# A change to a kernel

A Trainium2 kernel in raw Bass. Each change is traced through the code before it is run; then its result is given, and at the end why.

## The inputs

From the reference program:

~~~python
kernel_name = 'mk_seq_postln_d1_jaxref_r8_f2b1ae'
~~~

The reference program's inputs, by name, type and shape:

~~~text
L0_attn_hidden_states: float32 [2, 512, 512]
L0_attn_w_in: float32 [1284, 512]
L0_attn_conv_w: float32 [768, 4]
L0_attn_conv_b: float32 [768]
L0_attn_A_log: float32 [4]
L0_attn_D: float32 [4]
L0_attn_dt_bias: float32 [4]
L0_attn_w_out: float32 [512, 512]
L0_attn_ln1_w: float32 [512]
L0_attn_ln2_w: float32 [512]
L0_attn_gate_w: float32 [1792, 512]
L0_attn_up_w: float32 [1792, 512]
L0_attn_down_w: float32 [512, 1792]
L0_ffn_w_gate: float32 [1376, 512]
L0_ffn_w_up: float32 [1376, 512]
L0_ffn_w_down: float32 [512, 1376]
~~~

## The kernel

This version passes the check below. Parts that the changes do not touch are left out, as marked.

~~~python
from contextlib import ExitStack
import numpy as np
import concourse.bass as bass
from concourse import mybir
F32 = mybir.dt.float32
F32R = mybir.dt.float32r
BF16 = mybir.dt.bfloat16
FP8 = mybir.dt.float8e4
ALU = mybir.AluOpType
ACT = mybir.ActivationFunctionType
P = 128
NB, L, D = 2, 512, 512
KD = D // P
NC = L // P
NT = NB * NC
H = 4
NX = 2 + H
NZ = H
TAPS = 4
FM = 1792 // P
I = 1376
FF = -(-I // P)
NIN = (NX + NZ) // 2
EPS = 1e-5
RAW = 2 * KD * P
SCAN_ACT = 6
FILL = 8
NPRE = 11
def build_schedule():
    steps, loads = [], []
    def load(kind, *which):
        loads.append((kind, *which))
        return ("load", len(loads) - 1)
    def scan_parts(b):
        parts = []
        for r in range(NC + 2):
            state = [("state", b, r - 1)] if 1 <= r <= NC else []
            enter = [("chunk", b, r)] if r < NC else []
            norm = [("norm2", b, r - 2)] if r >= 2 else []
            decay = [("decay", b, r)] if r < NC else []
            if r + 1 < NC:
                decay.append(("until", b, r + 1))
            leave = [("outproj", b, r - 1)] if 1 <= r <= NC else []
            turn = [("turn2", b, r - 2)] if r >= 2 else []
            parts += [([], state + enter, norm), (decay, turn + leave, [])]
        return parts
# ... lines 47 to 50 left out
    parts = scan_parts(0)
    for j in range(NX + NZ):
        before, after, last = parts.pop(0) if j >= NX + NZ - 2 else ([], [], [])
        steps += before + [("inproj", 0, j)]
        if j in (0, 2):
            steps.append(load("in", 3 + j // 2))
        if j == 5:
            steps.append(("until", 0, 0))
        if 1 <= j <= NC:
            steps.append(("turn1", NC + j - 1))
        if 2 <= j < NX + 2:
            steps.append(("silu", 0, j - 2))
        if j in (5, 6):
            steps.append(load("out", j - 5))
        if j == NX + NZ - 2:
            steps.append(("dt", 1))
        if j == NX + NZ - 1:
            steps.append(("dtturn", 1))
        steps += after + [("conv", 0, j)] + last
        if j == 3:
            steps.append(("dtturn", 0))
    sums = [("sumgu", f) for f in range(FF)] + [("sumdn", p) for p in range(FF // 2 + 1)]
    later = scan_parts(1)
    for j in range(NX + NZ):
        before, after, last = parts.pop(0)
        if j >= NX + NZ - 2:
# ... lines 77 to 89 left out
    assert not parts
    for s in range(NX + NZ):
        before, after, last = later.pop(0)
        first, second = [("p1", s)], [("p2", s - 1)] if s >= 1 else []
        turned = [c for kind, *_, c in after if kind == "turn2"]
        if s == NX + NZ - 1:
            steps += before + after + first + [("thigh", NC - 1), ("tlow", NC - 1)] + second + [("gsplit", 0)]
        elif s == SCAN_ACT:
            steps += before + second + after + first + last
        else:
            steps += before + first
            for step in after:
                steps.append(step)
                if step[0] == "turn2":
                    steps.append(("thigh", step[2]))
            steps += second + [("tlow", c) for c in turned] + last
# ... lines 106 to 114 left out
    def ternary():
        which = tern.pop(0)
        halves = 1 if which == ("qdn", FF // 2) and FF % 2 else 2
        return [load(*which)], [("quant", which, i) for i in range(halves)]
# ... lines 119 to 162 left out
    between = [("ln1a", 0), ("ln1", 0), ("ln1a", 1), ("ln1", 1), ("ln1x", 0), ("ln1a", 2), ("ln1", 2), ("ln1x", 1),
               ("ln1t", 0), ("ln1a", 3), ("ln1", 3), ("ln1x", 2), ("ln1t", 1), ("ln1x", 3), ("ln1t", 2), ("ln1t", 3)]
# ... lines 165 to 169 left out
        between = between[2:]
# ... lines 171 to 177 left out
    between = [("ln1a", 4), ("ln1a", 5), ("ln1a", 6), ("ln1a", 7), ("ln1", 4), ("ln1", 5), ("ln1x", 4), ("ln1", 6),
               ("ln1x", 5), ("ln1t", 4), ("ln1", 7), ("ln1x", 6), ("ln1t", 5), ("ln1x", 7), ("ln1t", 6), ("ln1t", 7)]
    dn_wide = list(range(FF // 2 + 1))
    for b in range(NB):
        for f in range(FF):
            if b == 0:
                steps += between[:2]
                between = between[2:]
            steps.append(("ffn", b, f))
            if b == 0 and f in (1, 2, 3, 5, 7, 9):
                steps.append(("qcvdn", dn_wide.pop(0)))
            if f >= 1:
                steps.append(("inter", b, f - 1))
            if tern and f in (2, 4):
# ... lines 192 to 203 left out
SCHEDULE, LOADS = build_schedule()
RAW_SLOTS = 3
DN_EARLY = 9
GA_SLOTS = 3
A22_SLOTS = 3
ACT_SLOTS = 4
WARM_UP = 30
KEEP_WARM = {1: 11, 2: 8, 3: 9}
IN_ON_DVE = 2
INPROJ = [n for n, w in enumerate(LOADS) if w[0] == "in"]
SPLITS = [n for n, w in enumerate(LOADS) if w[0] in ("out", "dn")]
PRODUCTS = [s for s in SCHEDULE if s[0] in ("p1", "p2", "p3", "p4", "p5", "p6", "p7")]
def psum_jobs():
    a, b = [], []
    for s in SCHEDULE:
        kind, at = s[0], s[1:]
        if kind == "dt":
            a.append(("dt", *at))
        elif kind == "inproj":
            a.append(("in", *at))
        elif kind == "p1":
            (a if at[0] < NPRE else b).append(("al", *at))
        elif kind in ("p6", "p3"):
            a.append((kind, *at))
        elif kind == "p7":
            a.append(("p74", *at))
        elif kind == "p5":
            b.append((kind, *at))
        elif kind == "ffn":
            a += [("fg", *at), ("fu", *at)]
        elif kind in ("turn1", "ln1t", "scales", "dtturn"):
            b.append((kind, *at))
        elif kind == "chunk":
            b += [("xb", *at), ("cb", *at), ("seg", *at)] + ([("csb", *at)] if at[1] > 0 else [])
        elif kind == "state":
            b += ([("st", *at)] if at[1] < NC - 1 else []) + [("y", *at)]
        elif kind in ("outproj", "turn2", "ffndown"):
            b.append((kind, *at))
        elif kind == "down" and at[1] == 0:
            (a if at[0] else b).extend(("down", at[0], c) for c in range(NC))
    return a, b
JOBS_A, JOBS_B = psum_jobs()
JOB_A, JOB_B = {j: n for n, j in enumerate(JOBS_A)}, {j: n for n, j in enumerate(JOBS_B)}
BY_PRODUCTS = ("al", "p3", "p5", "p6", "p74")
DONE_A = [j for j in JOBS_A if j[0] not in BY_PRODUCTS]
DONE_B = [j for j in JOBS_B if j[0] not in BY_PRODUCTS]
def layer_kernel(nc, hidden, w_in, w_dt, conv_w, conv_b, a_log, d_skip, dt_bias, w_out, ln1_w, ln2_w,
                 w_gu, w_dn, f_gu, f_dn, out):
    with ExitStack() as ctx:
        def sb(name, shape, dt=F32, scope=ctx):
            return scope.enter_context(nc.sbuf_tensor(name, shape, dt))
        def sem(name):
            return ctx.enter_context(nc.semaphore(name))
        x = sb("x", [P, NT, D])
        xT_h = sb("xT_h", [P, KD, NB * L], F32R)
        xT_l = sb("xT_l", [P, KD, NB * L], F32R)
        raw = sb("raw", [P, RAW_SLOTS, RAW])
# ... lines 261 to 289 left out
        def overlay(*tiles):
            scope, end, made = ExitStack(), 0, []
            for name, offset, shape, dt in tiles:
                if offset > end:
                    sb(f"up_to_{name}", [P, (offset - end) // 4], F32, scope)
                made.append(sb(name, shape, dt, scope))
                end = offset + int(np.prod(shape[1:])) * {F32: 4, F32R: 4, BF16: 2, FP8: 1}[dt]
            scope.close()
            return made
# ... lines 299 to 319 left out
        dn_early, act_hl, dn_late = overlay(("dn_early", 0, [P, DN_EARLY, 2, D], F32R),
                                            ("act_hl", 94208, [P, ACT_SLOTS, 2, L], F32R),
                                            ("dn_late", 110592, [P, FM - DN_EARLY, 2, D], F32R))
# ... lines 323 to 327 left out
        psA = ctx.enter_context(nc.psum_tensor("psA", [P, 4, 512], F32))
        psB = ctx.enter_context(nc.psum_tensor("psB", [P, 4, 512], F32))
# ... lines 330 to 334 left out
        high_ready = sem("high_ready")
        low_ready = sem("low_ready")
# ... lines 337 to 353 left out
        xTh_ready = sem("xTh_ready")
# ... lines 355 to 369 left out
        acth_ready = sem("acth_ready")
        actl_ready = sem("actl_ready")
# ... lines 372 to 374 left out
        wsum_ready = sem("wsum_ready")
        gb_high = sem("gb_high")
        gb_low = sem("gb_low")
        a22_high = sem("a22_high")
        a22_low = sem("a22_low")
        t_ready = sem("t_ready")
        t_high = sem("t_high")
        t_low = sem("t_low")
        p_done = sem("p_done")
        e_ready = sem("e_ready")
        v_ready = sem("v_ready")
        c22_ready = sem("c22_ready")
        s12_ready = sem("s12_ready")
        c21_ready = sem("c21_ready")
        silu0_ready = sem("silu0_ready")
        qcv_ready = sem("qcv_ready")
        qdn_ready = sem("qdn_ready")
        sum_ready = sem("sum_ready")
        tern_ready = sem("tern_ready")
        bn_ready = sem("bn_ready")
        ln1_ready = sem("ln1_ready")
        inth_ready = sem("inth_ready")
        int_ready = sem("int_ready")
        out_ready = sem("out_ready")
# ... lines 399 to 401 left out
        def bank_a(job):
            return psA[:, JOB_A[job] % 4, :]
        def bank_b(job):
            return psB[:, JOB_B[job] % 4, :]
        def freed_a(job):
            return a_free[JOB_A[job] % 4], JOB_A[job] // 4 + 1
        def freed_b(job):
            return b_free[JOB_B[job] % 4], JOB_B[job] // 4 + 1
        def done_a(job):
            return a_done, DONE_A.index(job) + 1
        def done_b(job):
            return b_done, DONE_B.index(job) + 1
        def done_p(kind, f):
            return p_done, PRODUCTS.index((kind, f)) + 1
        def bank_of(job):
            return bank_a(job) if job in JOB_A else bank_b(job)
        def freed(job):
            return freed_a(job) if job in JOB_A else freed_b(job)
        def completed(job):
            return done_a(job) if job in JOB_A else done_b(job)
        def turned_b1(c):
            return bank_b(("turn2", 1, c)).rearrange("p (k q) -> p k q", k=KD)
        def heads(tile):
            return tile.rearrange("p (h q) -> p h q", h=H)
        def chunk(c):
            return slice(c * P, (c + 1) * P)
        def load_number(*load):
            return LOADS.index(load)
        def split_count(*load):
            return SPLITS.index(load_number(*load)) + 1
        def in_split(i):
            return (in_low_ready, i + 1) if i < IN_ON_DVE else (in_low_late, i + 1 - IN_ON_DVE)
        def dn_place(f):
            if f >= DN_EARLY:
                return dn_late, f - DN_EARLY
            return dn_early, (f + 6) % 8 if f < 8 else f
        def dn_tile(f):
            tile, slot = dn_place(f)
            return tile[:, slot, 0, :], tile[:, slot, 1, :]
        def dn_parts(p):
            (tile, slot), (other, _) = dn_place(2 * p), dn_place(2 * p + 1)
            if tile is other:
                return [(slice(0, RAW), tile[:, slot:slot + 2, 0, :], tile[:, slot:slot + 2, 1, :])]
            return [(slice(0, D), tile[:, slot:slot + 1, 0, :], tile[:, slot:slot + 1, 1, :]),
                    (slice(D, RAW), other[:, 0:1, 0, :], other[:, 0:1, 1, :])]
        def dn_place_free(p):
            if p == 0:
                return done_p("p2", FM - 1)
            if p == 1:
                return done_p("p5", FM - 1)
            return freed_a(("p74", FM - 1))
        def by_tile(columns):
            return columns.rearrange("p (t d) -> p t d", d=D)
        def raw_arrived(eng, n):
            eng.wait_ge(raw_loaded[n % RAW_SLOTS], 16 * (n // RAW_SLOTS + 1))
        def split_parts(n):
            kind, *at = LOADS[n]
            if kind == "in":
                return win_h[:, at[0], :], win_l[:, at[0], :]
            return wout_h[:, at[0], :], wout_l[:, at[0], :]
        def down_used(n):
            b, f = divmod(n, FM)
            if f == FM - 1:
                return completed(("down", b, NC - 1))
            return act_free, (FM - 1) * b + f + 1
        TERN = [n for n, w in enumerate(LOADS) if w[0] in ("qgu", "qdn")]
        SUMS = [n for n, w in enumerate(LOADS) if w[0] in ("sumgu", "sumdn")]
        TURNS = [s for s in SCHEDULE if s[0] in ("turn1", "ln1t") or s[:2] == ("turn2", 0)]
        NORMS = [s for s in SCHEDULE if s[0] in ("norm1", "outproj", "ln1", "ln2")]
        N_CONST = 16 * 6
        def norm_number(step):
            return NORMS.index(step)
        def tile_of(step):
            return step[1] if len(step) == 2 else NC * step[1] + step[2]
        def raw_used(n):
            kind, *at = LOADS[n]
            if kind in ("out", "dn"):
                return [(low_ready, SPLITS.index(n) + 1)]
            if kind == "in":
                return [in_split(INPROJ.index(n))]
            if kind == "ga":
                return [(ga_low, at[0] + 1)]
            if kind == "gb":
                return [(wsum_ready, 2 * at[0] + 2), (a22_low, at[0] + 1)]
            if n in TERN:
                return [(tern_ready, TERN.index(n) + 1)]
            return [(sum_ready, sum(sum_parts(m) for m in SUMS[:SUMS.index(n) + 1]))]
        def sum_parts(n):
            return 2 if LOADS[n][0] == "sumgu" else down_width(LOADS[n][1]) // D
        def down_width(p):
            return RAW if 2 * p + 1 < FF else D
        block = ctx.enter_context(nc.Block())
        @block.sync
        def _(sp):
            def load_x(t):
                sp.dma_start(x[:, t, :], hidden[t]).then_inc(x_loaded[t], 16)
# ... lines 498 to 509 left out
            for n, (kind, *at) in enumerate(LOADS):
# ... lines 511 to 514 left out
                wide = down_width(at[0]) if kind in ("sumdn", "qdn") else KD * P if kind == "ga" else RAW
                sp.dma_start(raw[:, n % RAW_SLOTS, 0:wide], src[:, 0:wide]).then_inc(raw_loaded[n % RAW_SLOTS], 16)
                if n == 1:
                    for t in range(NC, NT):
# ... lines 519 to 526 left out
        def _(pool):
            chain = [0]
            def link(ins):
                chain[0] += 1
                ins.then_inc(pool_chain, 1)
                pool.wait_ge(pool_chain, chain[0])
            def reciprocal_deviation(step, mean_square, factor):
                i = norm_number(step)
                link(nc.gpsimd.tensor_scalar(var[:, i:i + 1], mean_square, factor, EPS, ALU.mult, ALU.add))
                nc.gpsimd.tensor_tensor(rstd[:, i:i + 1], var[:, i:i + 1], minus_half[:], ALU.pow)\
                    .then_inc(rstd_ready, 1)
# ... lines 538 to 551 left out
            def prepare():
                pool.wait_ge(consts_loaded, N_CONST)
                pool.wait_ge(wdt_ready, 2)
                nc.gpsimd.tensor_tensor(wdt[:, :, H:2 * H], wdt_raw[:], wdt[:, :, 0:H].bitcast(F32), ALU.subtract)\
                    .then_inc(wdt_ready, 1)
                nc.gpsimd.tensor_tensor(heads(diag_d[:]), ident[:].unsqueeze(1).to_broadcast([P, H, P]),
                                        dskip_sb[:].unsqueeze(2).to_broadcast([P, H, P]), ALU.mult)\
                    .then_inc(diag_ready, 1)
            def low_part_of_input(n):
                high, low = split_parts(n)
                pool.wait_ge(in_high_ready, INPROJ.index(n) + 1)
                raw_arrived(pool, n)
                nc.gpsimd.tensor_tensor(low, raw[:, n % RAW_SLOTS, :], high.bitcast(F32), ALU.subtract)\
                    .then_inc(in_low_late, 1)
            def weight_sums(n):
                f = LOADS[n][1]
                raw_arrived(pool, n)
                if f == 0:
                    pool.wait_ge(*done_b(("outproj", NB - 1, NC - 1)))
                a11, a12, a21, a22_raw = (raw[:, n % RAW_SLOTS, 2 * P * i:2 * P * (i + 1)] for i in range(4))
                s3, s4, s2, s1 = (wsum[:, f % 2, 2 * P * i:2 * P * (i + 1)] for i in range(4))
                link(nc.gpsimd.tensor_tensor(s1, a21, a22_raw, ALU.add))
                nc.gpsimd.tensor_tensor(s2, s1, a11, ALU.subtract).then_inc(wsum_ready, 1)
                nc.gpsimd.tensor_tensor(s3, a11, a21, ALU.subtract)
                pool.wait_ge(wsum_ready, 2 * f + 1)
                nc.gpsimd.tensor_tensor(s4, a12, s2, ALU.subtract).then_inc(wsum_ready, 1)
            def low_parts_of_sums(f):
                for i, cols in enumerate((slice(RAW // 2, RAW), slice(0, RAW // 2))):
                    pool.wait_ge(gb_high, 2 * f + i + 1)
                    nc.gpsimd.tensor_tensor(beta[:, f % 2, 1, cols], wsum[:, f % 2, cols],
                                            beta[:, f % 2, 0, cols].bitcast(F32), ALU.subtract).then_inc(gb_low, 1)
            def up_to_query(t):
                b, c = t // NC, t % NC
                pool.wait_ge(dt_ready, b + 1)
                if t >= 1:
                    last = ((t - 1) // NC, (t - 1) % NC)
                    pool.wait_ge(*done_b(("csb" if last[1] > 0 else "seg", *last)))
                for to, part in ((until_h, adt_h), (until_l, adt_l)):
                    nc.gpsimd.tensor_tensor(
# ... lines 591 to 598 left out
            for step in SCHEDULE:
                kind, at = step[0], step[1:]
                if kind == "load" and LOADS[at[0]][0] == "out":
                    n = at[0]
                    high, low = split_parts(n)
                    pool.wait_ge(high_ready, SPLITS.index(n) + 1)
                    raw_arrived(pool, n)
                    nc.gpsimd.tensor_tensor(low, raw[:, n % RAW_SLOTS, :], high.bitcast(F32), ALU.subtract)\
                        .then_inc(low_ready, 1)
                elif kind == "load" and LOADS[at[0]][0] == "dn":
                    n = at[0]
                    pool.wait_ge(high_ready, SPLITS.index(n) + 1)
                    raw_arrived(pool, n)
                    for cols, high, low in dn_parts(LOADS[n][1]):
                        last = nc.gpsimd.tensor_tensor(low, by_tile(raw[:, n % RAW_SLOTS, cols]), high.bitcast(F32),
                                                       ALU.subtract)
                    last.then_inc(low_ready, 1)
                elif kind == "act":
                    b, f = at
                    n = FM * b + f
                    pool.wait_ge(acth_ready, n + 1)
                    high, low = act_hl[:, n % ACT_SLOTS, 0, :], act_hl[:, n % ACT_SLOTS, 1, :]
                    nc.gpsimd.tensor_tensor(low, act[:, f, b, :], high.bitcast(F32), ALU.subtract)\
                        .then_inc(actl_ready, 1)
                elif kind == "load" and LOADS[at[0]][0] == "gb":
                    weight_sums(at[0])
                elif kind == "gsplit":
                    low_parts_of_sums(at[0])
                elif kind == "norm1":
                    pool.wait_ge(sq_ready, at[0] + 1)
# ... lines 629 to 635 left out
                elif kind == "decay":
                    b, c = at
                    t = NC * b + c
                    if c < NC - 1:
# ... lines 640 to 642 left out
                        if i >= 1:
                            before = (b, c - 1) if c else (b - 1, NC - 2)
                            pool.wait_ge(*done_b(("st", *before)))
                        nc.gpsimd.tensor_tensor(heads(xs[:]), xnbn[:, 0:P].unsqueeze(1).to_broadcast([P, H, P]),
                                                wend[:, t % 2, :].unsqueeze(2).to_broadcast([P, H, P]), ALU.mult)\
# ... lines 648 to 669 left out
                elif kind == "inter":
# ... lines 671 to 674 left out
                    nc.gpsimd.tensor_tensor(int_l[:, f, :], prod_t[:, n % 2, :], int_h[:, f, :].bitcast(F32),
                                            ALU.subtract).then_inc(int_ready, 1)
        @block.scalar
        def _(s):
            def prepare():
                s.wait_ge(consts_loaded, N_CONST)
                s.wait_ge(wdt_ready, 1)
                nc.scalar.activation(wdt[:, :, 0:H], wdt_raw[:], ACT.Copy).then_inc(wdt_ready, 1)
                nc.scalar.activation(aneg[:], alog_sb[:], ACT.Exp).then_inc(aexp_ready, 1)
            sums = 0
            for step in SCHEDULE:
                kind, at = step[0], step[1:]
                if kind == "load" and LOADS[at[0]][0] in ("in", "out"):
# ... lines 688 to 690 left out
                    nc.scalar.activation(high, raw[:, n % RAW_SLOTS, :], ACT.Copy)\
                        .then_inc(in_high_ready if n in INPROJ else high_ready, 1)
                elif kind == "load" and LOADS[at[0]][0] == "dn":
                    n = at[0]
                    raw_arrived(s, n)
                    s.wait_ge(*dn_place_free(LOADS[n][1]))
                    for cols, high, _ in dn_parts(LOADS[n][1]):
                        last = nc.scalar.activation(high, by_tile(raw[:, n % RAW_SLOTS, cols]), ACT.Copy)
                    last.then_inc(high_ready, 1)
                elif kind == "load" and LOADS[at[0]][0] in ("sumgu", "sumdn"):
                    n = at[0]
                    what, f = LOADS[n]
                    raw_arrived(s, n)
                    if what == "sumgu":
                        parts = [(slice(0, RAW // 2), f), (slice(RAW // 2, RAW), FF + f)]
# ... lines 706 to 749 left out
                elif kind == "thigh":
                    c = at[0]
                    s.wait_ge(t_ready, 2 * c + 1)
                    nc.scalar.activation(tT_h[:, 0:2, :, chunk(c)], t_f[:, 0:2], ACT.Copy).then_inc(t_high, 1)
                    s.wait_ge(t_ready, 2 * c + 2)
                    nc.scalar.activation(xT_h[:, 0:2, chunk(NC + c)], t_f[:, 3], ACT.Copy)
                    nc.scalar.activation(xT_h[:, 2:4, chunk(NC + c)], turned_b1(c)[:, 2:4, :], ACT.Copy)
                    nc.scalar.activation(tT_h[:, 2, :, chunk(c)], t_f[:, 2], ACT.Copy).then_inc(t_high, 1)
                elif kind in ("turn1", "ln1t") or step[:2] == ("turn2", 0):
                    t = tile_of(step)
                    s.wait_ge(*done_b(step))
                    if kind == "turn2":
                        nc.scalar.activation(xT_f[:, :, chunk(t)], bank_b(step).rearrange("p (k q) -> p k q", k=KD),
                                             ACT.Copy)
                    nc.scalar.activation(xT_h[:, :, chunk(t)], bank_b(step).rearrange("p (k q) -> p k q", k=KD),
                                         ACT.Copy).then_inc(xTh_ready, 1)
                elif kind == "dt":
                    b = at[0]
                    s.wait_ge(*done_a(("dt", b)))
                    nc.scalar.activation(nrm[0:2 * H, b, :], bank_a(("dt", b))[0:2 * H, :], ACT.Copy)\
                        .then_inc(freed_a(("dt", b))[0], 1)
                elif kind == "dtturn":
# ... lines 772 to 790 left out
                elif kind == "chunk":
# ... lines 792 to 801 left out
                    if c > 0:
# ... lines 803 to 806 left out
                        s.wait_ge(gend_ready, (NC - 1) * b + c)
                        nc.scalar.activation(ecs[:], bank_b(job), ACT.Exp).then_inc(freed_b(job)[0], 1)
                elif kind == "state":
                    t = tile_of(step)
                    s.wait_ge(*freed_b(("y", *at)))
                    if t >= 1:
                        s.wait_ge(sq_ready, NT + t)
                    nc.scalar.activation(yt_h[:], yt[:], ACT.Copy).then_inc(yth_done, 1)
                elif kind == "outproj":
                    t = tile_of(step)
# ... lines 817 to 819 left out
                elif kind == "p1":
# ... lines 821 to 824 left out
                    if f == SCAN_ACT:
                        s.wait_ge(*freed_b(("y", 1, NC - 1)))
                    nc.scalar.activation(act[:, f, 1, :], bank_of(("al", f)), ACT.Copy).then_inc(e_ready, 1)
                elif kind == "p2":
                    f = at[0]
# ... lines 830 to 840 left out
                elif kind == "act":
# ... lines 842 to 844 left out
                    if n >= ACT_SLOTS:
                        s.wait_ge(*down_used(n - ACT_SLOTS))
                    else:
                        s.wait_ge(*done_p("p3", FM - 2 + n // 2))
                    nc.scalar.activation(act_hl[:, n % ACT_SLOTS, 0, :], act[:, f, b, :], ACT.Copy)\
                        .then_inc(acth_ready, 1)
                elif kind == "qcv":
                    f = at[0]
                    s.wait_ge(tern_ready, [LOADS[n] for n in TERN].index(("qgu", f)) + 1)
                    s.wait_ge(actl_ready, FM + f + 1)
                    nc.scalar.activation(q_gu[:, f, :], q8[:, f, :], ACT.Copy).then_inc(qcv_ready, 1)
                elif kind == "qcvdn":
                    p = at[0]
                    s.wait_ge(*completed(("down", NB - 1, NC - 1)))
                    s.wait_ge(tern_ready, [LOADS[n] for n in TERN].index(("qdn", p)) + 1)
                    nc.scalar.activation(q_dn[:, 2 * p:2 * p + down_width(p) // D, :],
                                         by_tile(q8[:, p, 0:down_width(p)]), ACT.Copy).then_inc(qdn_ready, 1)
                elif kind == "ffn":
                    b, f = at
# ... lines 864 to 866 left out
                    if n >= 2:
                        s.wait_ge(*freed_a(("fu", (n - 2) // FF, (n - 2) % FF)))
                    nc.scalar.activation(gate_t[:, n % 2, :], bank_a(job), ACT.Copy).then_inc(freed_a(job)[0], 1)
                elif kind == "inter":
                    b, f = at
                    n = FF * b + f
                    s.wait_ge(*freed_a(("fu", b, f)))
                    nc.scalar.activation(int_h[:, f, :], prod_t[:, n % 2, :], ACT.Copy).then_inc(inth_ready, 1)
        @block.vector
        def _(v):
            chain = [0]
            def link(ins):
                chain[0] += 1
                ins.then_inc(dve_chain, 1)
                v.wait_ge(dve_chain, chain[0])
            def turned(step):
                n = TURNS.index(step)
                t = tile_of(step)
                v.wait_ge(xTh_ready, n + 1)
                nc.vector.tensor_tensor(xT_l[:, :, chunk(t)], bank_b(step).rearrange("p (k q) -> p k q", k=KD),
                                        xT_h[:, :, chunk(t)].bitcast(F32), ALU.subtract)\
                    .then_inc(freed_b(step)[0], 1)
            def statistics(t, i):
                link(nc.vector.bn_stats(bn6[:, i % 2, :], x[:, t, :]))
                nc.vector.bn_aggr(mv[:, i, :], bn6[:, i % 2, :]).then_inc(bn_ready, 1)
            for step in SCHEDULE:
# ... lines 893 to 900 left out
                                                   scalar=rstd[:, norm_number(step):norm_number(step) + 1],
                                                   in1=ln1_sb[:], op0=ALU.mult, op1=ALU.mult).then_inc(nrm_ready, 1)
                elif kind == "turn2" and at[0] == 1:
                    c = at[1]
                    b12, b22 = turned_b1(c)[:, 0:2, :], turned_b1(c)[:, 2:4, :]
                    v.wait_ge(*done_b(step))
                    link(nc.vector.tensor_tensor(t_f[:, 0], b12, xT_f[:, 0:2, chunk(c)], ALU.subtract))
                    nc.vector.tensor_tensor(t_f[:, 1], b22, t_f[:, 0], ALU.subtract).then_inc(t_ready, 1)
                    v.wait_ge(t_ready, 2 * c + 1)
                    nc.vector.tensor_tensor(t_f[:, 3], t_f[:, 1], xT_f[:, 0:2, chunk(c)], ALU.subtract)
                    nc.vector.tensor_tensor(t_f[:, 2], xT_f[:, 2:4, chunk(c)], t_f[:, 1], ALU.subtract)\
                        .then_inc(t_ready, 1)
                elif kind == "tlow":
                    c = at[0]
                    v.wait_ge(t_high, 2 * c + 1)
                    nc.vector.tensor_tensor(tT_l[:, 0:2, :, chunk(c)], t_f[:, 0:2],
                                            tT_h[:, 0:2, :, chunk(c)].bitcast(F32), ALU.subtract).then_inc(t_low, 1)
                    v.wait_ge(t_high, 2 * c + 2)
                    nc.vector.tensor_tensor(xT_l[:, 0:2, chunk(NC + c)], t_f[:, 3],
# ... lines 920 to 924 left out
                    nc.vector.tensor_tensor(tT_l[:, 2, :, chunk(c)], t_f[:, 2],
                                            tT_h[:, 2, :, chunk(c)].bitcast(F32), ALU.subtract).then_inc(t_low, 1)
                elif kind == "load" and LOADS[at[0]][0] == "ga":
                    n = at[0]
# ... lines 929 to 944 left out
                elif kind == "load" and at[0] in INPROJ[:IN_ON_DVE]:
                    n = at[0]
                    high, low = split_parts(n)
                    v.wait_ge(in_high_ready, INPROJ.index(n) + 1)
                    raw_arrived(v, n)
                    nc.vector.tensor_tensor(low, raw[:, n % RAW_SLOTS, :], high.bitcast(F32), ALU.subtract)\
# ... lines 951 to 1012 left out
                elif kind == "state":
# ... lines 1014 to 1036 left out
                    v.wait_ge(yth_done, t + 1)
                    nc.vector.tensor_tensor(yt_l[:], yt[:], yt_h[:].bitcast(F32), ALU.subtract).then_inc(y_ready, 1)
                elif kind == "outproj":
                    t = tile_of(step)
                    v.wait_ge(*done_b(step))
                    before = ("dtturn", t) if t < 2 else ("turn2", (t - 2) // NC, (t - 2) % NC)
                    v.wait_ge(*done_b(before))
                    nc.vector.tensor_tensor(nrm[:, t % 2, :], bank_b(step), x[:, t, :], ALU.add)\
                        .then_inc(freed_b(step)[0], 1)
# ... lines 1046 to 1060 left out
                elif kind == "p5":
                    f = at[0]
                    v.wait_ge(*done_p("p5", f))
                    v.wait_ge(*freed_a(("p6", f)))
                    nc.vector.tensor_tensor(v_t[:], bank_b(("p5", f)), u_t[:, f % 2, :], ALU.add).then_inc(v_ready, 1)
                elif kind == "p7":
                    f = at[0]
# ... lines 1068 to 1101 left out
                    v.wait_ge(*freed_b(step))
                    link(nc.vector.tensor_scalar(scl[:, 3:6], scl[:, 0:3], 1.0 / (I * D), None, ALU.mult))
                    link(nc.vector.tensor_scalar(scl[:, 6:9], scl[:, 3:6], EPS, 0.5, ALU.add, ALU.mult))
                    link(nc.vector.tensor_scalar(scl[:, 9:12], scl[:, 6:9], -1.0, None, ALU.mult))
                    link(nc.vector.tensor_tensor(scl[:, 12:13], scl[:, 3:4], scl[:, 4:5], ALU.mult))
                    link(nc.vector.tensor_tensor(scl[:, 13:14], scl[:, 12:13], scl[:, 5:6], ALU.mult))
                elif kind == "quant":
                    (what, f), half = at
                    n = LOADS.index((what, f))
                    cols = slice(half * D, (half + 1) * D)
                    w = half if what == "qgu" else 2
                    raw_arrived(v, n)
                    if n == TERN[0]:
                        v.wait_ge(*done_b(("turn2", NB - 1, NC - 1)))
                    if what == "qdn":
                        v.wait_ge(qcv_ready, f + 1)
# ... lines 1118 to 1122 left out
                    if half == 1 or down_width(f) == D and what == "qdn":
                        last.then_inc(tern_ready, 1)
                elif kind == "ln1a":
                    t = at[0]
# ... lines 1127 to 1159 left out
                elif kind == "ln2":
# ... lines 1161 to 1163 left out
                    nc.vector.tensor_scalar(x[:, t, :], x[:, t, :], mv[:, NT + t, 0:1], rstd[:, i:i + 1],
                                            ALU.subtract, ALU.mult).then_inc(out_ready, 1)
        @block.tensor
        def _(pe):
            def open_a(job):
                if JOB_A[job] >= 4:
                    pe.wait_ge(a_free[JOB_A[job] % 4], JOB_A[job] // 4)
                return bank_a(job)
            def open_b(job):
                if JOB_B[job] >= 4:
                    pe.wait_ge(b_free[JOB_B[job] % 4], JOB_B[job] // 4)
                return bank_b(job)
            def split_product(ps, parts, low_weights):
                for i, (sh, _, mh, ml) in enumerate(parts):
                    nc.tensor.matmul(ps, sh, mh, start=i == 0, stop=False)
                    nc.tensor.matmul(ps, sh, ml, start=False, stop=False)
                if low_weights:
                    pe.wait_ge(*low_weights)
                for i, (_, sl, mh, _) in enumerate(parts):
                    done = nc.tensor.matmul(ps, sl, mh, start=False, stop=i == len(parts) - 1)
                return done
# ... lines 1185 to 1197 left out
            def moving_x(b, k):
                return xT_h[:, k:k + 2, b * L:(b + 1) * L], xT_l[:, k:k + 2, b * L:(b + 1) * L]
            def moving_t(i):
                return tT_h[:, i], tT_l[:, i]
            def sum_weights(f, i):
                return beta[:, f % 2, :, 2 * P * i:2 * P * (i + 1)]
            def turn(step, tile):
                ps = open_b(step)
                for k in range(KD):
                    done = nc.tensor.transpose(ps[:, chunk(k)], tile[:, chunk(k)], ident[:])
                done.then_inc(b_done, 1)
            def seq(tile, k, b):
                return tile[:, k, b * L:(b + 1) * L]
            pe.wait_ge(consts_ready, 1)
            def keep_warm(n):
                for _ in range(n):
                    nc.tensor.transpose(psA[:, 3, 0:P], ident[:], ident[:])
            keep_warm(WARM_UP)
            for step in SCHEDULE:
# ... lines 1217 to 1293 left out
                elif kind == "outproj":
                    t = tile_of(step)
                    pe.wait_ge(y_ready, t + 1)
                    pe.wait_ge(low_ready, split_count("out", 1))
                    ps = open_b(step)
                    w = [slice(D * (h % 2), D * (h % 2) + D) for h in range(H)]
                    split_product(ps, [(yt_h[:, chunk(h)], yt_l[:, chunk(h)], wout_h[:, h // 2, w[h]],
                                        wout_l[:, h // 2, w[h]]) for h in range(H)], None).then_inc(b_done, 1)
                elif kind == "p1":
                    f = at[0]
                    if f == 0:
                        for c in range(NC):
                            pe.wait_ge(*freed_b(("turn2", 0, c)))
                    pe.wait_ge(ga_high, f + 1)
                    ps = open_a(("al", f)) if f < NPRE else open_b(("al", f))
# ... lines 1309 to 1332 left out
                    pe.wait_ge(a22_low, f + 1)
                    pe.wait_ge(c22_ready, f + 1)
                    product(bank_a(("p74", f)), a22[:, f % A22_SLOTS], moving_t(2), False, None)
                elif kind == "down":
                    b, f = at
                    n = FM * b + f
                    pe.wait_ge(high_ready, split_count("dn", f // 2))
                    pe.wait_ge(actl_ready, n + 1)
                    high, low = dn_tile(f)
                    act_high = [act_hl[:, n % ACT_SLOTS, 0, chunk(c)] for c in range(NC)]
                    act_low = [act_hl[:, n % ACT_SLOTS, 1, chunk(c)] for c in range(NC)]
                    for c in range(NC):
                        job = ("down", b, c)
                        ps = bank_of(job) if f else open_a(job) if b else open_b(job)
                        nc.tensor.matmul(ps, act_high[c], high, start=f == 0, stop=False)
                        if c == 0:
                            pe.wait_ge(low_ready, split_count("dn", f // 2))
                        nc.tensor.matmul(ps, act_high[c], low, start=False, stop=False)
                        last = nc.tensor.matmul(ps, act_low[c], high, start=False, stop=f == FM - 1)
                        if f == FM - 1:
                            last.then_inc(a_done if b else b_done, 1)
                        elif c == NC - 1:
                            last.then_inc(act_free, 1)
                elif kind == "scales":
                    for used in raw_used(SUMS[-1]):
# ... lines 1358 to 1383 left out
def _columns(w, per):
    n_out, n_in = w.shape
    a = w.reshape(n_out // (per * P), per * P, n_in // P, P)
    return np.ascontiguousarray(a.transpose(0, 3, 2, 1)).reshape(n_out // (per * P), P, -1)
def _gate_up(gate, up):
    return np.ascontiguousarray(np.concatenate([_columns(gate, 1), _columns(up, 1)], axis=2))
def _down(w):
    n_out, n_in = w.shape
    a = w.T.reshape(n_in // (2 * P), 2, P, n_out)
    return np.ascontiguousarray(a.transpose(0, 2, 1, 3)).reshape(n_in // (2 * P), P, 2 * n_out)
def kernel(**inputs):
# ... lines 1395 to 1400 left out
    def padded(w, axis, tiles):
        pad = [(0, 0), (0, 0)]
        pad[axis] = (0, tiles * P - w.shape[axis])
        return np.pad(w, pad)
# ... lines 1405 to 1423 left out
    args = [nc.dram_tensor(f"in_{k}", v.shape, mybir.dt.from_np(v.dtype), kind="ExternalInput").ap()
            for k, v in arrays.items()]
    out = nc.dram_tensor("out", (NT, P, D), F32, kind="ExternalOutput").ap()
# ... lines 1427 to 1430 left out
~~~

## The check

Each version is built for the chip and then run in the instruction-level simulator with its race detector on. The run must end, and the outputs must be finite and agree with the reference within bounds. A version can fail by a data race, a semaphore race, a deadlock, NaN or inf, wrong values, a read of memory that it has not written, or a refusal by the build. The simulator fills memory that was never written with NaN and refuses most reads of bytes that still belong to an earlier tile.

## Change 1, to the kernel above

~~~diff
--- before.py
+++ after.py
@@ -54,7 +54,7 @@
         steps += before + [("inproj", 0, j)]
         if j in (0, 2):
             steps.append(load("in", 3 + j // 2))
-        if j == 5:
+        if j == 6:
             steps.append(("until", 0, 0))
         if 1 <= j <= NC:
             steps.append(("turn1", NC + j - 1))
@@ -67,7 +67,7 @@
         if j == NX + NZ - 1:
             steps.append(("dtturn", 1))
         steps += after + [("conv", 0, j)] + last
-        if j == 3:
+        if j == 5:
             steps.append(("dtturn", 0))
     sums = [("sumgu", f) for f in range(FF)] + [("sumdn", p) for p in range(FF // 2 + 1)]
     later = scan_parts(1)
@@ -93,9 +93,14 @@
         first, second = [("p1", s)], [("p2", s - 1)] if s >= 1 else []
         turned = [c for kind, *_, c in after if kind == "turn2"]
         if s == NX + NZ - 1:
-            steps += before + after + first + [("thigh", NC - 1), ("tlow", NC - 1)] + second + [("gsplit", 0)]
+            steps += before + first + after + [("thigh", NC - 1), ("tlow", NC - 1)] + second + [("gsplit", 0)]
         elif s == SCAN_ACT:
             steps += before + second + after + first + last
+        elif s == 0:
+            steps += before + after + first + last
+        elif turned and s < NX + NZ - 3:
+            steps += before + first + [("turn2", 1, *turned), ("thigh", *turned)] + second
+            steps += [step for step in after if step[0] != "turn2"] + [("tlow", *turned)] + last
         else:
             steps += before + first
             for step in after:
@@ -181,8 +186,9 @@
     for b in range(NB):
         for f in range(FF):
             if b == 0:
-                steps += between[:2]
-                between = between[2:]
+                now = 4 if f == 0 else 2
+                steps += between[:now]
+                between = between[now:]
             steps.append(("ffn", b, f))
             if b == 0 and f in (1, 2, 3, 5, 7, 9):
                 steps.append(("qcvdn", dn_wide.pop(0)))
@@ -211,7 +217,7 @@
 KEEP_WARM = {1: 11, 2: 8, 3: 9}
 IN_ON_DVE = 2
 INPROJ = [n for n, w in enumerate(LOADS) if w[0] == "in"]
-SPLITS = [n for n, w in enumerate(LOADS) if w[0] in ("out", "dn")]
+SPLITS = [n for n, w in enumerate(LOADS) if w[0] == "out"]
 PRODUCTS = [s for s in SCHEDULE if s[0] in ("p1", "p2", "p3", "p4", "p5", "p6", "p7")]
 def psum_jobs():
     a, b = [], []
@@ -378,6 +384,7 @@
         a22_high = sem("a22_high")
         a22_low = sem("a22_low")
         t_ready = sem("t_ready")
+        xTf_ready = sem("xTf_ready")
         t_high = sem("t_high")
         t_low = sem("t_low")
         p_done = sem("p_done")
@@ -389,6 +396,8 @@
         silu0_ready = sem("silu0_ready")
         qcv_ready = sem("qcv_ready")
         qdn_ready = sem("qdn_ready")
+        dnh_ready = sem("dnh_ready")
+        dnl_ready = sem("dnl_ready")
         sum_ready = sem("sum_ready")
         tern_ready = sem("tern_ready")
         bn_ready = sem("bn_ready")
@@ -475,8 +484,10 @@
             return step[1] if len(step) == 2 else NC * step[1] + step[2]
         def raw_used(n):
             kind, *at = LOADS[n]
-            if kind in ("out", "dn"):
+            if kind == "out":
                 return [(low_ready, SPLITS.index(n) + 1)]
+            if kind == "dn":
+                return [(dnl_ready, at[0] + 1)]
             if kind == "in":
                 return [in_split(INPROJ.index(n))]
             if kind == "ga":
@@ -605,21 +616,6 @@
                     raw_arrived(pool, n)
                     nc.gpsimd.tensor_tensor(low, raw[:, n % RAW_SLOTS, :], high.bitcast(F32), ALU.subtract)\
                         .then_inc(low_ready, 1)
-                elif kind == "load" and LOADS[at[0]][0] == "dn":
-                    n = at[0]
-                    pool.wait_ge(high_ready, SPLITS.index(n) + 1)
-                    raw_arrived(pool, n)
-                    for cols, high, low in dn_parts(LOADS[n][1]):
-                        last = nc.gpsimd.tensor_tensor(low, by_tile(raw[:, n % RAW_SLOTS, cols]), high.bitcast(F32),
-                                                       ALU.subtract)
-                    last.then_inc(low_ready, 1)
-                elif kind == "act":
-                    b, f = at
-                    n = FM * b + f
-                    pool.wait_ge(acth_ready, n + 1)
-                    high, low = act_hl[:, n % ACT_SLOTS, 0, :], act_hl[:, n % ACT_SLOTS, 1, :]
-                    nc.gpsimd.tensor_tensor(low, act[:, f, b, :], high.bitcast(F32), ALU.subtract)\
-                        .then_inc(actl_ready, 1)
                 elif kind == "load" and LOADS[at[0]][0] == "gb":
                     weight_sums(at[0])
                 elif kind == "gsplit":
@@ -696,7 +692,7 @@
                     s.wait_ge(*dn_place_free(LOADS[n][1]))
                     for cols, high, _ in dn_parts(LOADS[n][1]):
                         last = nc.scalar.activation(high, by_tile(raw[:, n % RAW_SLOTS, cols]), ACT.Copy)
-                    last.then_inc(high_ready, 1)
+                    last.then_inc(dnh_ready, 1)
                 elif kind == "load" and LOADS[at[0]][0] in ("sumgu", "sumdn"):
                     n = at[0]
                     what, f = LOADS[n]
@@ -758,11 +754,11 @@
                 elif kind in ("turn1", "ln1t") or step[:2] == ("turn2", 0):
                     t = tile_of(step)
                     s.wait_ge(*done_b(step))
+                    nc.scalar.activation(xT_h[:, :, chunk(t)], bank_b(step).rearrange("p (k q) -> p k q", k=KD),
+                                         ACT.Copy).then_inc(xTh_ready, 1)
                     if kind == "turn2":
                         nc.scalar.activation(xT_f[:, :, chunk(t)], bank_b(step).rearrange("p (k q) -> p k q", k=KD),
-                                             ACT.Copy)
-                    nc.scalar.activation(xT_h[:, :, chunk(t)], bank_b(step).rearrange("p (k q) -> p k q", k=KD),
-                                         ACT.Copy).then_inc(xTh_ready, 1)
+                                             ACT.Copy).then_inc(xTf_ready, 1)
                 elif kind == "dt":
                     b = at[0]
                     s.wait_ge(*done_a(("dt", b)))
@@ -904,6 +900,7 @@
                     c = at[1]
                     b12, b22 = turned_b1(c)[:, 0:2, :], turned_b1(c)[:, 2:4, :]
                     v.wait_ge(*done_b(step))
+                    v.wait_ge(xTf_ready, c + 1)
                     link(nc.vector.tensor_tensor(t_f[:, 0], b12, xT_f[:, 0:2, chunk(c)], ALU.subtract))
                     nc.vector.tensor_tensor(t_f[:, 1], b22, t_f[:, 0], ALU.subtract).then_inc(t_ready, 1)
                     v.wait_ge(t_ready, 2 * c + 1)
@@ -1105,6 +1102,21 @@
                     link(nc.vector.tensor_scalar(scl[:, 9:12], scl[:, 6:9], -1.0, None, ALU.mult))
                     link(nc.vector.tensor_tensor(scl[:, 12:13], scl[:, 3:4], scl[:, 4:5], ALU.mult))
                     link(nc.vector.tensor_tensor(scl[:, 13:14], scl[:, 12:13], scl[:, 5:6], ALU.mult))
+                elif kind == "load" and LOADS[at[0]][0] == "dn":
+                    n = at[0]
+                    v.wait_ge(dnh_ready, LOADS[n][1] + 1)
+                    raw_arrived(v, n)
+                    for cols, high, low in dn_parts(LOADS[n][1]):
+                        last = nc.vector.tensor_tensor(low, by_tile(raw[:, n % RAW_SLOTS, cols]), high.bitcast(F32),
+                                                       ALU.subtract)
+                    last.then_inc(dnl_ready, 1)
+                elif kind == "act":
+                    b, f = at
+                    n = FM * b + f
+                    v.wait_ge(acth_ready, n + 1)
+                    high, low = act_hl[:, n % ACT_SLOTS, 0, :], act_hl[:, n % ACT_SLOTS, 1, :]
+                    nc.vector.tensor_tensor(low, act[:, f, b, :], high.bitcast(F32), ALU.subtract)\
+                        .then_inc(actl_ready, 1)
                 elif kind == "quant":
                     (what, f), half = at
                     n = LOADS.index((what, f))
@@ -1336,7 +1348,7 @@
                 elif kind == "down":
                     b, f = at
                     n = FM * b + f
-                    pe.wait_ge(high_ready, split_count("dn", f // 2))
+                    pe.wait_ge(dnh_ready, f // 2 + 1)
                     pe.wait_ge(actl_ready, n + 1)
                     high, low = dn_tile(f)
                     act_high = [act_hl[:, n % ACT_SLOTS, 0, chunk(c)] for c in range(NC)]
@@ -1346,7 +1358,7 @@
                         ps = bank_of(job) if f else open_a(job) if b else open_b(job)
                         nc.tensor.matmul(ps, act_high[c], high, start=f == 0, stop=False)
                         if c == 0:
-                            pe.wait_ge(low_ready, split_count("dn", f // 2))
+                            pe.wait_ge(dnl_ready, f // 2 + 1)
                         nc.tensor.matmul(ps, act_high[c], low, start=False, stop=False)
                         last = nc.tensor.matmul(ps, act_low[c], high, start=False, stop=f == FM - 1)
                         if f == FM - 1:
~~~

### Trace

1. Hunks in order.
   - `until` for (0,0) moves from j=5 to j=6, and `dtturn 0` from after conv 3 to after conv 5.
   - The p1/p2 phase reorders `p1`, `p2`, `turn2`, `thigh` and `tlow` for s=0, 3, 5 and 9.
   - At f=0 of batch 0, four `between` entries are issued instead of two.
   - `SPLITS` loses `dn`. New semaphores are `xTf_ready`, `dnh_ready` and `dnl_ready`, and `raw_used` for `dn` becomes `dnl_ready`.
   - The low parts of `dn` and `act` move from GpSimd to VectorE.
   - ScalarE now copies `xT_h` before `xT_f` for `turn2` of batch 0, with `xTf_ready` on the second copy.
   - VectorE's `turn2` for batch 1 waits for `xTf_ready`.
   - TensorE's `down` waits for the new dn semaphores.

2. Does `until` now precede its dt data? `up_to_query` waits for `dt_ready` of b+1. `dtturn 0` is appended at the end of j=5 and `until` follows at j=6, so the relative order stays. `turn1` covers j=1..4, so the last `turn1` job now precedes `dtturn 0` in JOBS_B. The numbering is derived from SCHEDULE, so all engines agree on it.

3. Do the s branches lose a step?
   - `scan_parts` gives 2*(NC+2)=12 parts. Two go to the tail of the preceding loop and ten are popped by s, so s takes part s+2.
   - The turn parts are odd: s=3, 5, 7, 9 carry c=0, 1, 2, 3. The new branch takes s=3 and s=5; `("thigh", *turned)` has one c.
   - At s=0, `second` is empty, so omitting it loses nothing.
   - At s=9, `first` merely precedes `after`.
   - At s=6, state (1,3) still precedes `p1(6)`, which waits for `freed_b(("y", 1, NC-1))`.
   - `t_f` is reused at the next turn2 only after `tlow` on the same VectorE queue, and `tlow` waits for `t_high` 2c+2.
   
   No missing step or cyclic wait shows here. The overlay that `act` slot 9 uses is left out.

4. Do the four early `between` entries exhaust the list? It has 16 entries. f=0 takes four and later trips take two, so six more trips suffice of the remaining ten. The first four are `ln1a 4..7`, which precede every `ln1` that uses them.

5. Are the dn counts right?
   - ScalarE increments `dnh_ready` once per load, after its last part. VectorE waits for p+1, writes the low parts and increments `dnl_ready`.
   - For f=0, 6 and 10, TensorE waits for 1, 4 and 6. This agrees with one increment per pair, provided dn loads come in ascending p; the load placement is left out.
   - The raw slot is released by `dnl_ready`, after both readers: VectorE reads after ScalarE's increment.
   - The low bytes are free because `dnh_ready` follows `s.wait_ge(*dn_place_free(...))`.
   - For p of 2 or more that wait is the freeing of `("p74", FM-1)`. Whether VectorE reaches such a load before that work depends on omitted schedule lines, so no finding is drawn.

6. Is `act` on VectorE sound? At n=0 ScalarE waits for p3 completion and increments `acth_ready` to 1; VectorE waits for 1. At n=4 ScalarE waits for the use of slot 0, `act_free` 1, and VectorE inherits that order. At n=27 `acth_ready` is 28, with slot 3. TensorE waits for `actl_ready` n+1, still one increment per step by one engine. Both operands are SBUF, which is legal on VectorE.

7. Does the reader of `xT_f` wait? `v.wait_ge(xTf_ready, c + 1)` names the increment for chunk c, since ScalarE issues turn2 (0,0..3) in order. The SBUF read is closed. The PSUM side needs its own check.

8. After the change ScalarE runs
   `nc.scalar.activation(xT_h..., bank_b(step)...).then_inc(xTh_ready, 1)`
   and then the second read, `xT_f` from the same `bank_b(step)`. VectorE's `turned` waits only `v.wait_ge(xTh_ready, n + 1)`, reads that bank, and does `.then_inc(freed_b(step)[0], 1)`. Thus two engines may read one bank at once. The Trainium skill's PSUM page says ScalarE-read with VectorE-read on one bank and quadrant raises PSUM_COLLISION. The old order placed the `xT_f` copy ahead of the increment.

9. Can TensorE also overwrite the bank during the `xT_f` read? `open_b` waits only for `b_free` of the bank, and VectorE raises it without `xTf_ready`.
   - c=0: turn2 (0,0) is job T. Next come outproj (0,1)=T+1, st (0,2)=T+2, y (0,2)=T+3 and xb (0,3)=T+4, in T's bank.
   - c=1: T+1 is outproj (0,2), then y (0,3), turn2 (0,2), and outproj (0,3)=T+4.

10. Does some other wait order TensorE behind the `xT_f` read?
    - For c=1, outproj (0,3) waits for `y_ready` 4. That follows `yth_done` 4 from ScalarE's state (0,3), later on its strict FIFO than the `xT_f` copy. This closes c=1's overwrite.
    - For c=0, outproj (0,1) waits for `y_ready` 2, fed by state (0,1), which precedes turn2 (0,0). The banks opened by T+1..T+3 belong to cb, seg and csb of chunk 2; csb is freed by ScalarE's exp before the turn.
    - ScalarE's own state (0,2) step waits for y to be freed, and no printed TensorE wait before xb (0,3) needs its result.
    - The TensorE lines of `state` and `chunk` are left out, so a hidden wait cannot be excluded. On the printed lines the overwrite by xb (0,3) is unordered with the `xT_f` read.

11. Does step 10 remove step 8's overlap for c=1? It orders only TensorE's write. VectorE's read still depends solely on `xTh_ready`, so the overlap stands for every c.

12. Ranking: the counts for dn and act close, and the reordered schedule shows no printed cycle. The leading fault is the early release of the turn2 bank: VectorE reads it beside ScalarE's second read and frees it to TensorE before that read is ordered. The forecast is a data race on psB, first at turn2 (0,0). An omitted wait ordering the overwrite, together with a detector that tolerates two concurrent reads, remains the main route to a pass.

Verdict before the run: it fails with a data race (chance of passing: 27 in 100).

### Result

The version failed with a data race.

~~~text
PsumBankConflict: PSUM bank conflict (core 0): DVE READ(psB) and the earlier Activation READ(psB) both use PSUM bank 6, partitions 0-31, and nothing orders them: the earlier instruction is Activation instruction #74 and engine DVE is only synchronized with Activation instructions through #73.
Prior Instruction I-908 : ACT Activation out=[dt.float32@xT_f_set:[[2048, 128], [512, 4], [1, 128]]] in=[dt.float32@psB_set+1024:[[2048, 128], [1, 512]], 0, 1, 0] func=ActivationFunctionType.Copy  update:S[xTf_ready]++1
Current Instruction I-1829 : DVE TensorTensor wait:S[xTh_ready]>=9 out=[dt.float32r@xT_l_set:[[4096, 128], [1024, 4], [1, 128]]] in=[dt.float32@psB_set+1024:[[2048, 128], [1, 512]], dt.float32@xT_h_set:[[4096, 128], [1024, 4], [1, 128]]] op=AluOpType.subtract  update:S[b_free2]++1
~~~

## Trying a fix

Step 8 found this. The earlier access, Activation #74, is the `xT_f` copy raising `xTf_ready`; the current DVE subtract waits for `xTh_ready` 9, covering only #73, and raises `b_free2`. Bank 6 is psB's bank 2. `turned` needs `xTf_ready` for `turn2` only.

~~~diff
--- before.py
+++ after.py
@@ -880,4 +880,6 @@
                 t = tile_of(step)
                 v.wait_ge(xTh_ready, n + 1)
+                if step[0] == "turn2":
+                    v.wait_ge(xTf_ready, step[2] + 1)
                 nc.vector.tensor_tensor(xT_l[:, :, chunk(t)], bank_b(step).rearrange("p (k q) -> p k q", k=KD),
                                         xT_h[:, :, chunk(t)].bitcast(F32), ALU.subtract)\
~~~

The DVE read now follows both ScalarE reads, and its `b_free` increment carries that order to TensorE. For chunks 0 to 3 the counts are 1 to 4, and ScalarE raises each straight after `xT_h` with no wait between, so no cycle appears. The remaining risk is a second fault hidden by the first, most likely in the `dn` low parts moved to VectorE, whose load placement is left out. Chance of passing: 86 in 100.

The patched version passed the check.

The run confirms that with the added wait in `turned` no conflict is left that the check reports; the patched version was not run on a chip. The patch cures the fault: VectorE's read and its release of the bank follow both ScalarE reads. It gives up VectorE's start beside the `xT_f` copy, and keeps the early `xTh_ready`. The batch-1 wait on `xTf_ready` is now redundant. The `dn` and `act` moves passed, though no run tested them alone.

## Why change 1 failed

The rule is the message's: two engines' reads of one PSUM bank and quadrant need an order. Before the change, the `xT_f` copy stood ahead of the `xT_h` copy on ScalarE's strict FIFO, so the increment of `xTh_ready` covered both reads.

The Trainium skill's PSUM page agrees: ScalarE-read against VectorE-read on one bank and quadrant raised PSUM_COLLISION, status 1004, on 20 of 20 measured executes, and colliding readers mostly got wrong data. The result on a chip would be at risk whenever the two reads overlap, which is likely here because the increment on the `xT_h` copy releases VectorE's read while the `xT_f` copy is ScalarE's next instruction; not run.

The trace in hindsight. The forecast before the first run was right. Step 8 decided it, and step 12 placed it at `turn2` (0,0), which `xTh_ready>=9` and the `xT_f` output at offset 0 confirm.

The result settles step 12's doubt whether the detector tolerates two concurrent reads: it does not. The possible overwrite by xb (0,3) in steps 9 and 10 was not reported; it rested partly on left-out TensorE lines. The patched version does not have it, since `b_free` now follows VectorE's wait for `xTf_ready`. Step 5 left the early-load question open because of omitted schedule lines; the patched version keeps those `dn` lines and passes, so in the simulator they hold.

When two reads of one PSUM bank on an engine are swapped, check that whoever reads the bank next or releases it on another engine is still ordered after the last of them, by an increment on that read or on a later compute instruction or drain of that engine; a new semaphore on the later read helps only those that wait on it or are ordered after such a wait, and unordered reads of one bank and quadrant by two engines conflict as well.
